# A change to a kernel

A Trainium2 kernel in raw Bass. Each change is traced through the code before it is run; then its result is given, and at the end why.

## The inputs

The reference program's inputs, by name, type and shape:

~~~text
x: float32 [8, 512, 256]
ctx_1024: float32 [8, 512, 256]
mask_1x1xSxS2_bk0: bool [1, 1, 512, 512]
L0_attn_Wq_down: float32 [256, 1024]
L0_attn_Wk_down: float32 [256, 1024]
L0_attn_Wv_down: float32 [256, 1024]
L0_attn_Wq_up_c: float32 [64, 8]
L0_attn_Wq_up_e: float32 [64, 8]
L0_attn_Wk_up_c: float32 [64, 8]
L0_attn_Wk_up_e: float32 [64, 8]
L0_attn_Wv_up: float32 [64, 16]
L0_attn_Wc: float32 [256, 256]
L0_xattn_w_q: float32 [256, 256]
L0_xattn_b_q: float32 [256]
L0_xattn_w_k: float32 [256, 256]
L0_xattn_b_k: float32 [256]
L0_xattn_w_v: float32 [256, 256]
L0_xattn_b_v: float32 [256]
L0_xattn_w_o: float32 [256, 256]
L0_xattn_b_o: float32 [256]
L0_ffn_router_w: float32 [256, 8]
L0_ffn_router_b: float32 [8]
L0_ffn_w1: float32 [8, 256, 1024]
L0_ffn_b1: float32 [8, 1024]
L0_ffn_w2: float32 [8, 1024, 256]
L0_ffn_b2: float32 [8, 256]
~~~

## The kernel

This version passes the check below. Parts that the changes do not touch are left out, as marked.

~~~python
import concourse.bass as bass
from concourse import mybir
from contextlib import ExitStack
F32 = mybir.dt.float32
F32R = mybir.dt.float32r
BF16 = mybir.dt.bfloat16
I32 = mybir.dt.int32
U8 = mybir.dt.uint8
ALU = mybir.AluOpType
ACT = mybir.ActivationFunctionType
AX = mybir.AxisListType
P = 128
B, S, C = 8, 512, 256
H, DH = 16, 16
LAT = 64
TT = S // P
KT = C // P
GROUPS, GH = 4, 4
PAIRS = H // 2
TURNS = 2 * B
NG = TURNS * GROUPS
SPAN = 16 * GROUPS
KEY_ROW = 3
SHIFT_ROW = 63
P1_ROWS = 63
ST_ROWS = 64
VW = DH + 1
VROW = H * VW + 16
BIG = float(2 ** 30)
EPS = 1e-5
E_N, DFF, CAP = 8, 1024, 512
NT = B * TT
NTOK = B * S
ROW = C + E_N
AHEAD = 13
ORDER = {"pv": 0, "st": 1, "p1": 2}
M_KINDS = ("xt", "qk", "v", "mt", "og", "ot", "y", "xt3", "lg", "bo")
def is_cross(t):
    return t >= B
def turned_by_vector(s):
    return s[0] == "qk" and s[1] == 0 and s[3] == 1
def pooled(s):
    return s[0] == "qk" and (not is_cross(s[1]) or s[2] == 0) and not turned_by_vector(s)
def high_first(s):
    return s[0] in ("xt", "ot") or (s[0] == "qk" and is_cross(s[1]) and s[2] == 1) or by_scalar(s)
def by_scalar(s):
    return s[0] == "xt3" or (s[0] == "v" and (is_cross(s[1]) or s[1] == 0)) or (s[0] == "qk" and is_cross(s[1]) and s[2] == 0)
def second_reader(s):
    return high_first(s) and not by_scalar(s)
def program():
    at = {}
    def put(u, *step):
        at.setdefault(u, []).append(step)
# ... lines 54 to 70 left out
        far, near, own, after = (SPAN * (t + i) for i in (-2, -1, 0, 1))
# ... lines 72 to 104 left out
    base = SPAN * (B - 2)
# ... lines 106 to 119 left out
def ordinals(steps, of):
    place = {}
    for s in steps:
        if of(s):
            place[s] = len(place)
    return place
STEPS = program()
M = ordinals(STEPS, lambda s: s[0] in M_KINDS)
BY_M = sorted(M, key=M.get)
HI = ordinals(STEPS, high_first)
FREED = ordinals([s[1:] if s[0] == "rest" else s for s in STEPS if not (s[0] in M_KINDS and second_reader(s))],
                 lambda s: s[0] in M_KINDS and not by_scalar(s))
PO = ordinals(STEPS, pooled)
def attention(nc, x_in, x1, x_out, table, dram, ident, identb, logits):
    ctx = ExitStack()
    with ctx:
        def sb(n, shape, dt):
            return ctx.enter_context(nc.sbuf_tensor(n, shape, dt))
        def sem(n):
            return ctx.enter_context(nc.semaphore(n))
# ... lines 140 to 181 left out
        zero = sb("zero", [P, 1], F32)
# ... lines 183 to 197 left out
        ps_p1 = ctx.enter_context(nc.psum_tensor("ps_p1", [P, 3, S], F32))
        ps_st = ctx.enter_context(nc.psum_tensor("ps_st", [P, 2, S], F32))
        ps_o = ctx.enter_context(nc.psum_tensor("ps_o", [P, S], F32))
        ps_m = ctx.enter_context(nc.psum_tensor("ps_m", [P, 2, S], F32))
# ... lines 202 to 256 left out
        STACK_DMAS = 12
        MASK_LINKS = 9
        x_v = [a.rearrange("(b t p) c -> b p t c", b=B, p=P) for a in (x_in, x1, x_out, table)]
        key_dram = nc.dram_tensor("key_mask", [1, S], F32).ap()
        def width(g, kt):
            return 0 if is_cross(g // GROUPS) else kt * P
        def keys_of(g, qt):
            return S if is_cross(g // GROUPS) else (qt + 1) * P
        def p1_tile(n):
            return n % 2, n // 2 % TT, n // 8
        def evicted(engine, s):
            if by_scalar(s):
                engine.wait_ge(h_done, HI[s] + 1)
            else:
                engine.wait_ge(m_free, FREED[s] + 1)
        def rope_of(s):
            return rope2 if PO[s] in (1, 3, 5) else rope
        def m_bank(s):
            return ps_m[:, M[s] % 2, :]
        turned = [ps_st[:, 0, :], ps_st[:, 1, :], ps_o[:, :]]
        def head_order(w):
            return w.rearrange("p (r d j) -> p r d j", r=2, d=DH)
        def head_from(bank):
            return bank.rearrange("p (j r d) -> p r d j", r=2, d=DH)
# ... lines 281 to 283 left out
            def xload(t):
                if t > 0:
                    sp.wait_ge(xn_ready, t)
                if is_cross(t):
                    sp.wait_ge(stored, 16 * (t - B + 1))
                sp.dma_start(xin[:, :, :], x_v[t // B][t % B]).then_inc(x_loaded, 16)
# ... lines 290 to 399 left out
            def link(ins):
                chain[0] += 1
                ins.then_inc(pool_chain, 1)
                pool.wait_ge(pool_chain, chain[0])
            def deviation(i):
                v, y, a = (lnw[:, i, k, :] for k in range(3))
                link(nc.gpsimd.tensor_scalar(out=v, in0=mv[:, i, :, 1], scalar1=1.0, scalar2=EPS, op0=ALU.mult, op1=ALU.add))
                link(nc.gpsimd.tensor_tensor(out=y, in0=v, in1=half_neg[:, :], op=ALU.pow))
                link(nc.gpsimd.tensor_tensor(out=a, in0=y, in1=y, op=ALU.mult))
                link(nc.gpsimd.tensor_tensor(out=a, in0=a, in1=v, op=ALU.mult))
                link(nc.gpsimd.tensor_scalar(out=a, in0=a, scalar1=-0.5, scalar2=1.5, op0=ALU.mult, op1=ALU.add))
                link(nc.gpsimd.tensor_tensor(out=y, in0=y, in1=a, op=ALU.mult))
            def normalize(x, i, done):
                for t in range(TT):
                    last = nc.gpsimd.tensor_scalar(out=xn[:, t, :], in0=x[:, t, :], scalar1=mv[:, i, t, 0:1],
                                                   scalar2=lnw[:, i, 1, t:t + 1], op0=ALU.subtract, op1=ALU.mult)
                last.then_inc(done, 1)
            def split(hi, lo, src, done):
                link(nc.gpsimd.tensor_scalar(out=hi, in0=src, scalar1=1.0, scalar2=0.0, op0=ALU.mult, op1=ALU.add))
                nc.gpsimd.tensor_tensor(out=lo, in0=src, in1=hi.bitcast(F32), op=ALU.subtract).then_inc(done, 1)
# ... lines 420 to 506 left out
            def fold(i):
                pe.wait_ge(down_loaded[i], 16)
                for half in range(2):
                    for j in range(4):
                        pair = 4 * half + j
                        last = nc.tensor.matmul(ps_p1[32 * j:32 * j + 32, i, half * C:(half + 1) * C], up[:, i, :],
                                                down[i][:, pair * C:(pair + 1) * C], start=True, stop=True)
                last.then_inc(prep_mm, 1)
            def turn_weights(i):
                pe.wait_ge(prep_raw, i + 1)
                for ct in range(KT):
                    for half in range(2):
                        at = ct * C + half * P
                        last = nc.tensor.transpose(turned[i][:, at:at + P], folded[i][:, half * C + ct * P:half * C + ct * P + P], ident[:, :])
                last.then_inc(prep_turned, 1)
            def three(out, w, wsl, x_h, x_l, xsl, x_first):
                n = 0
                for kt in range(KT):
                    for wp, xp in ((0, x_h), (0, x_l), (1, x_h)):
                        a, c = w(wp, kt)[:, wsl], xp[:, kt, xsl]
                        last = nc.tensor.matmul(out, c if x_first else a, a if x_first else c,
                                                start=(n == 0), stop=(n == 3 * KT - 1))
                        n += 1
                return last
            def keep_busy(bank, n):
                for _ in range(n):
                    nc.tensor.matmul(bank, identb[:, :], lower_t[:, 0, :], start=True, stop=True)
# ... lines 534 to 712 left out
            def clear(buf):
                for rows, value, done in ((kst, zero, kst_zero), (qst, unit, qst_ones)):
                    for half in range(2):
                        nc.scalar.activation(rows[:, buf, 4 * half:4 * half + 4, :], value[:, :].unsqueeze(2).to_broadcast([P, 4, S]),
                                             ACT.Copy).then_inc(done, 1)
            def raw(i):
                act.wait_ge(prep_mm, i + 1)
                nc.scalar.activation(folded[i], ps_p1[:, i, :], ACT.Copy).then_inc(prep_raw, 1)
            def high_qk(i):
                act.wait_ge(prep_turned, i + 1)
                for ct in range(KT):
                    last = nc.scalar.activation(head_order(wqk[:, 0, i, ct, :]), head_from(turned[i][:, ct * C:(ct + 1) * C]), ACT.Copy)
                last.then_inc(prep_hi, 1)
# ... lines 726 to 807 left out
        def _(dve):
            chain = [0]
            def link(ins):
                chain[0] += 1
                ins.then_inc(dve_chain, 1)
                dve.wait_ge(dve_chain, chain[0])
            links = [0]
            def mask_link(ins, waits=True):
                links[0] += 1
                ins.then_inc(mask_chain, 1)
                if waits:
                    dve.wait_ge(mask_chain, links[0])
            def run(steps):
                for s in steps:
# ... lines 822 to 923 left out
                    elif kind == "lg":
                        at = (s[1] - B) * TT + 2 * s[2]
                        nc.vector.tensor_tensor(out=logits[:, at:at + 2, :], in0=bank[:, 0:2 * E_N].rearrange("p (t e) -> p t e", e=E_N),
                                                in1=rb[:, :].unsqueeze(1).to_broadcast([P, 2, E_N]), op=ALU.add).then_inc(m_free, 1)
                    elif kind == "mt":
                        if s[1] > 0:
# ... lines 930 to 952 left out
            def low_qk(i):
                dve.wait_ge(prep_hi, i + 1)
                for ct in range(KT):
                    last = nc.vector.tensor_tensor(out=head_order(wqk[:, 1, i, ct, :]), in0=head_from(turned[i][:, ct * C:(ct + 1) * C]),
                                                   in1=head_order(wqk[:, 0, i, ct, :]).bitcast(F32), op=ALU.subtract)
                last.then_inc(prep_lo, 1)
# ... lines 959 to 982 left out
            nc.vector.tensor_tensor(out=wv[:, 1, :, :], in0=turned[2].rearrange("p (a c) -> p a c", a=KT),
                                    in1=wv[:, 0, :, :].bitcast(F32), op=ALU.subtract).then_inc(prep_lo, 1)
            run(STEPS[second:third])
            dve.wait_ge(small_loaded, 80)
            run(STEPS[third:fourth])
            dve.wait_ge(prep_hi, 4)
            nc.vector.tensor_tensor(out=wo[:, 1, :, :], in0=wc_raw.rearrange("p (a c) -> p a c", a=KT),
                                    in1=wo[:, 0, :, :].bitcast(F32), op=ALU.subtract).then_inc(prep_lo, 1)
            dve.wait_ge(mask_mm, 3)
            mask_link(nc.vector.tensor_copy(key_mask, ps_o[0:1, :]), False)
            run(STEPS[fourth:])
def mixture(nc, out, table, logits, dram, ident, identb):
    ctx = ExitStack()
    with ctx:
        def sb(n, shape, dt):
            return ctx.enter_context(nc.sbuf_tensor(f"moe_{n}", shape, dt))
        def sem(n):
            return ctx.enter_context(nc.semaphore(f"moe_{n}"))
        FT = DFF // P
        CT = CAP // P
        HI, LO = 32, 16
        HIGH, LOW, HALF = 8, 7, 0.5
        top = sb("top", [P, NT], F32)
        tot = sb("tot", [P, NT], F32)
        score = sb("score", [P, 2, P], F32)
        ge = sb("ge", [P, 2, 2, P], BF16)
        bits = sb("bits", [P, 2, P], I32)
# ... lines 1010 to 1031 left out
        place_hi = sb("place_hi", [P, E_N, NT], I32)
        place_lo = sb("place_lo", [P, E_N, NT], I32)
        one = sb("one", [P, P], F32)
        before = sb("before", [P, P], BF16)
        own_row = sb("own_row", [P, E_N], BF16)
        same = sb("same", [P, P], BF16)
        same_before = sb("same_before", [P, P], BF16)
        spread = sb("spread", [HI, P], F32)
        quarter = sb("quarter", [P, 4], F32)
        iota = sb("iota", [P, HI], I32)
        tile_no = sb("tile_no", [P, NT], I32)
        part_no = sb("part_no", [P, 1], F32)
        part_i = sb("part_i", [P, 1], I32)
        hot_hi = sb("hot_hi", [P, 2, NT, HI], BF16)
        hot_lo = sb("hot_lo", [P, 2, NT, LO], BF16)
        hot_id = sb("hot_id", [P, 2, NT, 2, LO], BF16)
        id_part = sb("id_part", [HI, 2, LO], F32)
        id_tok = sb("id_tok", [HI, 2, LO], F32)
        id_wide = sb("id_wide", [P, 2, LO], F32)
        ids = sb("ids", [P, E_N, CT], I32)
        w1r = sb("w1r", [P, 2, KT, DFF], F32)
        w2r = sb("w2r", [P, 2, FT, C], F32)
        w1 = sb("w1", [P, 2, 2, KT, DFF], F32R)
        w2 = sb("w2", [P, 2, 2, FT, C], F32R)
        b1 = sb("b1", [P, E_N, FT], F32)
        b2 = sb("b2", [P, E_N, C], F32)
        tok = sb("tok", [P, 2, CT, ROW], F32)
        tok_h = sb("tok_h", [P, 2, KT, CAP], F32R)
        tok_l = sb("tok_l", [P, 2, KT, CAP], F32R)
# ... lines 1061 to 1064 left out
        own = sb("own", [P, 2, CT], F32)
        ps_a = ctx.enter_context(nc.psum_tensor("moe_ps_a", [P, 2, S], F32))
        ps_h = ctx.enter_context(nc.psum_tensor("moe_ps_h", [P, 2, S], F32))
        ps_y = ctx.enter_context(nc.psum_tensor("moe_ps_y", [P, CT, S], F32))
# ... lines 1069 to 1081 left out
        score_turned = sem("score_turned")
        sums_ready = sem("sums_ready")
        begins_ready = sem("begins_ready")
        rank_ready = sem("rank_ready")
        place_turned = sem("place_turned")
        hot_ready = sem("hot_ready")
        id_sum = sem("id_sum")
        id_ready = sem("id_ready")
        id_spread = sem("id_spread")
        ids_ready = sem("ids_ready")
        gathers_begun = sem("gathers_begun")
        first_rows = [sem(f"first_rows_{c}") for c in range(CT)]
        gathered = [sem(f"gathered_{q}") for q in range(2)]
        w_loaded = [sem(f"w_loaded_{q}") for q in range(2)]
        w_high = sem("w_high")
        w_low = sem("w_low")
        t_ready = sem("t_ready")
        own_kept = sem("own_kept")
        t_high = sem("t_high")
        t_free = sem("t_free")
        g_ready = sem("g_ready")
        relu_done = sem("relu_done")
        hid_high = sem("hid_high")
        hid_low = sem("hid_low")
# ... lines 1106 to 1109 left out
        def hid(buf, e, ft):
            if e == E_N - 1 and ft >= 4:
                term = 0 if buf is hid_h else 1
                return w1[:, (e + 1) % 2, term, (ft - 4) // 2, (ft - 4) % 2 * CAP:((ft - 4) % 2 + 1) * CAP]
            return buf[:, (e * FT + ft) % 4, :]
        block = ctx.enter_context(nc.Block())
        @block.sync
        def _(sp):
            sp.dma_start(b1[:, :, :], dram["b1"]).then_inc(in_loaded, 16)
            sp.dma_start(b2[:, :, :], dram["b2"].partition_broadcast(P)).then_inc(in_loaded, 16)
            def weights(e):
                q = e % 2
                if e >= 2:
                    sp.wait_ge(w_high, 4 * (e - 1))
                    sp.wait_ge(w_low, 4 * (e - 1))
                sp.dma_start(w1r[:, q, :, :], dram["w1"][e].rearrange("(k p) f -> p k f", p=P)).then_inc(w_loaded[q], 16)
                sp.dma_start(w2r[:, q, :, :], dram["w2"][e].rearrange("(k p) f -> p k f", p=P)).then_inc(w_loaded[q], 16)
            weights(0)
# ... lines 1128 to 1131 left out
            for e in range(2, E_N):
                weights(e)
            sp.wait_ge(scattered, 16 * CT * E_N)
        @block.gpsimd
        def _(pool):
            n = 0
            for op in (
                lambda: nc.gpsimd.memset(one[:, :], 1.0),
                lambda: nc.gpsimd.memset(before[:, :], 1.0),
                lambda: nc.gpsimd.affine_select(out=before[:, :], in_=before[:, :], compare_op=ALU.is_gt, fill=0.0,
                                                base=0, pattern=[[1, P]], channel_multiplier=-1),
                lambda: nc.gpsimd.iota(iota[:, :], pattern=[[1, HI]], base=0, channel_multiplier=0),
                lambda: nc.gpsimd.iota(tile_no[:, :], pattern=[[1, NT]], base=0, channel_multiplier=0),
                lambda: nc.gpsimd.iota(part_i[:, :], pattern=[[1, 1]], base=0, channel_multiplier=1),
                lambda: nc.gpsimd.tensor_copy(part_no[:, :], part_i[:, :]),
                lambda: nc.gpsimd.memset(spread[:, :], 0.0),
                lambda: nc.gpsimd.affine_select(out=spread[:, :].rearrange("h (k j) -> h k j", j=4), in_=spread[:, :].rearrange("h (k j) -> h k j", j=4),
                                                compare_op=ALU.not_equal, fill=1.0, base=0, pattern=[[-1, HI], [0, 4]], channel_multiplier=1),
            ):
                n += 1
                op().then_inc(pool_chain, 1)
                pool.wait_ge(pool_chain, n)
            pool.sem_inc(consts, 1)
            def gather(e):
                q = e % 2
                pool.wait_ge(ids_ready, e + 1)
                if e >= 2:
                    pool.wait_ge(t_ready, KT * (e - 1))
                    pool.wait_ge(own_kept, e - 1)
                for c in range(CT):
                    nc.gpsimd.indirect_dma_start(out=tok[:, q, c, :], out_offset=None, in_=table[:, :],
                                                 in_offset=bass.IndirectOffsetOnAxis(ap=ids[:, e, c:c + 1], axis=0)
                                                 ).then_inc(gathered[q] if e > 0 else first_rows[c], 16)
            def scatter(e):
                if e > 0:
                    pool.wait_ge(scattered, 16 * CT * e)
                for c in range(CT):
                    pool.wait_ge(weighted, CT * e + (c + 1))
                    nc.gpsimd.indirect_dma_start(out=out[:, :], out_offset=bass.IndirectOffsetOnAxis(ap=ids[:, e, c:c + 1], axis=0),
                                                 in_=part[:, e % 2, c, :], in_offset=None, compute_op=ALU.add).then_inc(scattered, 16)
            pool.wait_ge(scores_stored, 16)
            gather(0)
# ... lines 1174 to 1180 left out
        def _(pe):
# ... lines 1182 to 1186 left out
            for k in range(HIGH + LOW):
# ... lines 1188 to 1192 left out
                pe.wait_ge(cnt_ready, k + 1)
                nc.tensor.matmul(ps_h[:, 0, 1:3], same[:, :], cnt[:, :], start=True, stop=True).then_inc(cnt_sum, 1)
            pe.wait_ge(sums_ready, 1)
            nc.tensor.matmul(ps_h[:, 1, 0:4], same_before[:, :], sums[:, :, :].rearrange("p k h -> p (k h)"), start=True, stop=False)
# ... lines 1197 to 1202 left out
            for h in range(2):
                last = nc.tensor.transpose(ps_a[:, 1, h * P:(h + 1) * P], rank[:, h, :], ident[:, :])
            last.then_inc(place_turned, 1)
            pe.wait_ge(consts, 1)
            def list_ids(e):
                q = e % 2
                pe.wait_ge(hot_ready, e + 1)
                if e > 0:
                    pe.wait_ge(ids_ready, e)
                if e >= 2:
                    pe.wait_ge(t_free, KT * (e - 1))
                for t in range(NT):
                    last = nc.tensor.matmul(ps_a[0:HI, 0, 0:2 * LO], hot_hi[:, q, t, :], hot_id[:, q, t, :, :].rearrange("p a b -> p (a b)"),
                                            start=(t == 0), stop=(t == NT - 1))
                last.then_inc(id_sum, 1)
            def spread_ids(e):
                pe.wait_ge(id_ready, e + 1)
                nc.tensor.matmul(ps_a[:, 0, 64:64 + LO], spread[:, :], id_tok[:, e % 2, :], start=True, stop=True).then_inc(id_spread, 1)
            def turn_first_tokens():
                pe.wait_ge(ids_ready, 2)
                for c in range(CT):
                    pe.wait_ge(first_rows[c], 16)
                    for k in range(KT):
                        last = nc.tensor.transpose(ps_a[:, k, c * P:(c + 1) * P], tok[:, 0, c, k * P:(k + 1) * P], ident[:, :])
                        if c == CT - 1:
                            last.then_inc(t_ready, 1)
            def turn_tokens(e, k):
                q = e % 2
                pe.wait_ge(gathered[q], 16 * CT * (e // 2 + q))
                if k == 0:
                    pe.wait_ge(ids_ready, min(e + 2, E_N))
                pe.wait_ge(t_free, KT * (e - 1) + k + 1)
                for c in range(CT):
                    last = nc.tensor.transpose(ps_a[:, k, c * P:(c + 1) * P], tok[:, q, c, k * P:(k + 1) * P], ident[:, :])
                last.then_inc(t_ready, 1)
            def hidden(e, ft):
                q, i = e % 2, e * FT + ft
                if i >= 2:
                    pe.wait_ge(relu_done, i - 1)
                    pe.wait_ge(hid_high, i - 1)
                n = 0
                for k in range(KT):
                    if ft == 0:
                        pe.wait_ge(t_free, KT * e + k + 1)
                    for wp, xp in ((0, tok_h), (0, tok_l), (1, tok_h)):
                        last = nc.tensor.matmul(ps_h[:, i % 2, :], w1[:, q, wp, k, ft * P:(ft + 1) * P], xp[:, q, k, :],
                                                start=(n == 0), stop=(n == 3 * KT - 1))
                        n += 1
                last.then_inc(g_ready, 1)
            def result(e, ft):
                q, i = e % 2, e * FT + ft
                pe.wait_ge(hid_low, i + 1)
                if ft == 0 and e > 0:
                    pe.wait_ge(weighted, CT * e)
                for c in range(CT):
                    at = slice(c * P, (c + 1) * P)
                    for n, (xp, wp) in enumerate(((hid_h, 0), (hid_h, 1), (hid_l, 0))):
                        last = nc.tensor.matmul(ps_y[:, c, 0:C], hid(xp, e, ft)[:, at], w2[:, q, wp, ft, :],
                                                start=(ft == 0 and n == 0), stop=(ft == FT - 1 and n == 2))
                last.then_inc(y_ready, 1)
            def last_results():
                e = E_N - 1
                q = e % 2
                pe.wait_ge(weighted, CT * e)
                for c in range(CT):
                    at = slice(c * P, (c + 1) * P)
# ... lines 1269 to 1275 left out
            def keep_busy(n):
                for _ in range(n):
                    nc.tensor.matmul(ps_y[:, CT - 1, :], same[:, :], above[:, :, :].rearrange("p h k -> p (h k)").bitcast(BF16),
                                     start=True, stop=True)
            list_ids(0)
            spread_ids(0)
            keep_busy(9)
            list_ids(1)
            spread_ids(1)
            turn_first_tokens()
            keep_busy(2)
            for e in range(E_N - 1):
                pe.wait_ge(w_low, 4 * e + 2)
                for ft in range(FT):
                    hidden(e, ft)
                    if ft == 2:
                        pe.wait_ge(w_low, 4 * e + 4)
                    if ft >= 2:
                        result(e, ft - 2)
                    if e + 2 < E_N and ft == 2:
                        list_ids(e + 2)
# ... lines 1297 to 1301 left out
                result(e, FT - 1)
            pe.wait_ge(w_low, 4 * E_N)
            for ft in range(FT):
                hidden(E_N - 1, ft)
            last_results()
        @block.scalar
        def _(act):
# ... lines 1309 to 1315 left out
            def high_w(e, part):
                q = e % 2
                if part == 0:
                    act.wait_ge(w_loaded[q], 32 * (e // 2 + 1))
                    if e >= 2:
                        act.wait_ge(y_ready, FT * (e - 1))
                if part < 2:
                    nc.scalar.activation(w1[:, q, 0, part, :], w1r[:, q, part, :], ACT.Copy).then_inc(w_high, 1)
                else:
                    at = slice((part - 2) * FT // 2, (part - 1) * FT // 2)
                    nc.scalar.activation(w2[:, q, 0, at, :], w2r[:, q, at, :], ACT.Copy).then_inc(w_high, 1)
            def high_tokens(e, k):
                act.wait_ge(t_ready, KT * e + (k + 1))
                nc.scalar.activation(tok_h[:, e % 2, k, :], ps_a[:, k, :], ACT.Copy).then_inc(t_high, 1)
            for part in range(4):
                high_w(0, part)
            act.wait_ge(in_loaded, 32)
            for k in range(KT):
                high_tokens(0, k)
            for e in range(E_N):
                for ft in range(FT):
                    i = e * FT + ft
                    act.wait_ge(g_ready, i + 1)
                    if i >= 2:
                        act.wait_ge(hid_low, i - 1)
                    nc.scalar.activation(relu[:, i % 2, :], ps_h[:, i % 2, :], ACT.Relu, bias=b1[:, e, ft:ft + 1]).then_inc(relu_done, 1)
                    if i >= 4:
                        act.wait_ge(y_ready, min(i - 3, (E_N - 1) * FT))
                    nc.scalar.activation(hid(hid_h, e, ft), ps_h[:, i % 2, :], ACT.Relu, bias=b1[:, e, ft:ft + 1]).then_inc(hid_high, 1)
                    if e + 1 < E_N and 1 <= ft <= 4:
                        high_w(e + 1, ft - 1)
# ... lines 1347 to 1349 left out
        def _(dve):
            n = [0]
            def link(ins):
                n[0] += 1
                ins.then_inc(dve_chain, 1)
                dve.wait_ge(dve_chain, n[0])
            link(nc.vector.tensor_reduce(top[:, :], logits[:, :, :], AX.X, ALU.max))
            nc.vector.tensor_tensor(out=logits[:, :, :], in0=logits[:, :, :], in1=top[:, :].unsqueeze(2).to_broadcast([P, NT, E_N]),
                                    op=ALU.subtract).then_inc(exp_in, 1)
            with nc.allow_low_precision("zeros and ones"):
                link(nc.vector.tensor_reduce(own_row[:, :], identb[:, :].rearrange("p (t e) -> p e t", e=E_N), AX.X, ALU.max))
            link(nc.vector.tensor_copy(same[:, :].rearrange("p (t e) -> p t e", e=E_N), own_row[:, :].unsqueeze(1).to_broadcast([P, P // E_N, E_N])))
            nc.vector.memset(half_all[:, :], float(NT * P // 2 // (P // E_N)))
            nc.vector.tensor_scalar(out=same_half[:, :], in0=same[:, :], scalar1=-HALF, scalar2=None, op0=ALU.mult).then_inc(same_ready, 1)
            dve.wait_ge(exp_out, 1)
            link(nc.vector.tensor_reduce(tot[:, :], logits[:, :, :], AX.X, ALU.add))
# ... lines 1366 to 1421 left out
                        last = nc.vector.tensor_scalar(out=flags[:, h, :], in0=score[:, h, :], scalar1=limit, scalar2=0.0,
                                                       op0=op, op1=ALU.add, accum_out=sums[:, i, h:h + 1])
            dve.wait_ge(consts, 1)
            link(last)
            link(nc.vector.tensor_tensor(out=same_before[:, :], in0=same[:, :], in1=before[:, :], op=ALU.mult))
            dve.sem_inc(sums_ready, 1)
            link(nc.vector.tensor_reduce(quarter[:, :], ident[:, :].rearrange("p (k j) -> p j k", j=4), AX.X, ALU.max))
            dve.wait_ge(begins_ready, 1)
            nc.vector.tensor_scalar(out=need[:, :], in0=ps_h[:, 0, 0:1], scalar1=-1.0, scalar2=float(CAP), op0=ALU.mult, op1=ALU.add)
            link(nc.vector.tensor_copy(begins[:, :, :], ps_h[:, 1, 0:4].rearrange("p (k h) -> p k h", k=2)))
            for i, (up, flags) in enumerate(((up_tied, tied), (up_above, above))):
                for h in range(2):
                    last = nc.vector.tensor_tensor_scan(out=up[:, h, :], data0=one[:, :], data1=flags[:, h, :],
# ... lines 1435 to 1443 left out
            def places(some):
                link(nc.vector.tensor_scalar(out=place[:, some, :], in0=ps_a[:, 1, 0:2 * P].rearrange("p (t e) -> p e t", e=E_N)[:, some, :],
                                             scalar1=-1.0, scalar2=None, op0=ALU.add))
                link(nc.vector.tensor_scalar(out=place_hi[:, some, :], in0=place[:, some, :], scalar1=4, scalar2=None, op0=ALU.arith_shift_right))
                link(nc.vector.tensor_scalar(out=place_lo[:, some, :], in0=place[:, some, :], scalar1=LO - 1, scalar2=None, op0=ALU.bitwise_and))
            places(slice(0, 1))
            def one_hots(e):
                q = e % 2
                if e >= 2:
                    dve.wait_ge(id_sum, e - 1)
                hi, lo = (v[:, e, :].unsqueeze(2) for v in (place_hi, place_lo))
                nc.vector.tensor_tensor(out=hot_hi[:, q, :, :], in0=hi.to_broadcast([P, NT, HI]),
                                        in1=iota[:, :].unsqueeze(1).to_broadcast([P, NT, HI]), op=ALU.is_equal)
                link(nc.vector.tensor_tensor(out=hot_lo[:, q, :, :], in0=lo.to_broadcast([P, NT, LO]),
                                             in1=iota[:, 0:LO].unsqueeze(1).to_broadcast([P, NT, LO]), op=ALU.is_equal))
                nc.vector.tensor_tensor(out=hot_id[:, q, :, 0, :], in0=hot_lo[:, q, :, :],
                                        in1=tile_no[:, :].unsqueeze(2).to_broadcast([P, NT, LO]), op=ALU.mult)
                nc.vector.tensor_scalar(out=hot_id[:, q, :, 1, :], in0=hot_lo[:, q, :, :], scalar1=part_no[:, 0:1], scalar2=None,
                                        op0=ALU.mult).then_inc(hot_ready, 1)
            def take_ids(e):
                q = e % 2
                dve.wait_ge(id_sum, e + 1)
                link(nc.vector.tensor_copy(id_part[:, q, :], ps_a[0:HI, 0, LO:2 * LO]))
                nc.vector.scalar_tensor_tensor(out=id_tok[:, q, :], in0=ps_a[0:HI, 0, 0:LO], scalar=float(P), in1=id_part[:, q, :],
                                               op0=ALU.mult, op1=ALU.add).then_inc(id_ready, 1)
            def column_ids(e):
                q = e % 2
                dve.wait_ge(id_spread, e + 1)
                link(nc.vector.tensor_tensor(out=id_wide[:, q, :].rearrange("p (j c) -> p j c", j=4),
                                             in0=ps_a[:, 0, 64:64 + LO].rearrange("p (j c) -> p j c", j=4),
                                             in1=quarter[:, :].unsqueeze(2).to_broadcast([P, 4, 4]), op=ALU.mult))
                with nc.allow_low_precision("one of four is not zero"):
                    nc.vector.tensor_reduce(ids[:, e, :], id_wide[:, q, :].rearrange("p (j c) -> p c j", j=4), AX.X,
                                            ALU.add).then_inc(ids_ready, 1)
            def low_w(e, part):
                q = e % 2
                dve.wait_ge(w_high, 4 * e + part + 1)
                if part < 2:
                    out_, raw, hi = w1[:, q, 1, part, :], w1r[:, q, part, :], w1[:, q, 0, part, :]
                else:
                    at = slice((part - 2) * FT // 2, (part - 1) * FT // 2)
                    out_, raw, hi = w2[:, q, 1, at, :], w2r[:, q, at, :], w2[:, q, 0, at, :]
                nc.vector.tensor_tensor(out=out_, in0=raw, in1=hi.bitcast(F32), op=ALU.subtract).then_inc(w_low, 1)
            def low_tokens(e, k):
                dve.wait_ge(t_high, KT * e + (k + 1))
                if k == 0:
                    nc.vector.tensor_copy(own[:, e % 2, :], tok[:, e % 2, :, C + e]).then_inc(own_kept, 1)
                nc.vector.tensor_tensor(out=tok_l[:, e % 2, k, :], in0=ps_a[:, k, :], in1=tok_h[:, e % 2, k, :].bitcast(F32),
                                        op=ALU.subtract).then_inc(t_free, 1)
            def weigh_bias(e, c):
                if c == 0:
                    dve.wait_ge(own_kept, e + 1)
                    if e >= 2:
                        dve.wait_ge(scattered, 16 * CT * (e - 1))
                last = nc.vector.tensor_scalar(out=part[:, e % 2, c, :], in0=b2[:, e, :], scalar1=own[:, e % 2, c:c + 1],
                                               scalar2=None, op0=ALU.mult)
                if c == CT - 1:
                    link(last)
            dve.wait_ge(in_loaded, 32)
            one_hots(0)
            take_ids(0)
            column_ids(0)
            places(slice(1, E_N))
            one_hots(1)
            take_ids(1)
            column_ids(1)
            dve.wait_ge(gathers_begun, 1)
            for half in range(2):
                low_w(0, half)
            for k in range(KT):
                low_tokens(0, k)
            for half in range(2, 4):
                low_w(0, half)
            for e in range(E_N):
                for ft in range(FT):
                    i = e * FT + ft
                    dve.wait_ge(relu_done, i + 1)
                    dve.wait_ge(hid_high, i + 1)
                    nc.vector.tensor_tensor(out=hid(hid_l, e, ft), in0=relu[:, i % 2, :], in1=hid(hid_h, e, ft).bitcast(F32),
                                            op=ALU.subtract).then_inc(hid_low, 1)
                    if e == 0 and ft == 0:
                        one_hots(2)
# ... lines 1526 to 1550 left out
    def arr(k):
        return np.asarray(inputs[k])
    def stack_order(w):
        v = w.reshape(w.shape[:-1] + (PAIRS, 2, DH))
        n = v.ndim
        return v.transpose(tuple(range(n - 3)) + (n - 2, n - 1, n - 3)).reshape(w.shape)
# ... lines 1557 to 1580 left out
def decoder_layer(nc, dram, out):
    with ExitStack() as ctx:
        ident = ctx.enter_context(nc.sbuf_tensor("ident", [P, P], F32))
        identb = ctx.enter_context(nc.sbuf_tensor("identb", [P, P], BF16))
        logits = ctx.enter_context(nc.sbuf_tensor("logits", [P, NT, E_N], F32))
        made = ctx.enter_context(nc.semaphore("ident_made"))
        with nc.Block() as block:
            @block.gpsimd
            def _(pool):
                nc.gpsimd.memset(ident[:, :], 0.0).then_inc(made, 1)
                nc.gpsimd.memset(identb[:, :], 0.0).then_inc(made, 1)
                pool.wait_ge(made, 2)
                for t in (ident, identb):
                    nc.gpsimd.affine_select(out=t[:, :], in_=t[:, :], compare_op=ALU.not_equal, fill=1.0, base=0,
                                            pattern=[[-1, P]], channel_multiplier=1).then_inc(made, 1)
                pool.wait_ge(made, 4)
        x1 = nc.dram_tensor("x_after_self", [NTOK, C], F32).ap()
        table = nc.dram_tensor("rows_with_scores", [NTOK, ROW], F32).ap()
        attention(nc, dram["x"], x1, out, table, dram, ident, identb, logits)
        mixture(nc, out, table, logits, dram, ident, identb)
def kernel(**inputs):
# ... lines 1602 to 1606 left out
    for name, a in layout(inputs).items():
        arrays[f"in_{name}_dram"] = a
        dram[name] = nc.dram_tensor(f"in_{name}_dram", a.shape, mybir.dt.from_np(a.dtype), kind="ExternalInput").ap()
    out = nc.dram_tensor("out_dram", [NTOK, C], F32, kind="ExternalOutput").ap()
# ... lines 1611 to 1614 left out
~~~

## The check

Each version is built for the chip and then run in the instruction-level simulator with its race detector on. The run must end, and the outputs must be finite and agree with the reference within bounds. A version can fail by a data race, a semaphore race, a deadlock, NaN or inf, wrong values, a read of memory that it has not written, or a refusal by the build. The simulator fills memory that was never written with NaN and refuses most reads of bytes that still belong to an earlier tile. The race detector takes semaphore waits and drains, with what follows from them, as order. Queue order serves between TensorE's matmuls and transposes, except in the row-tile case below; on another engine it does not order a compute instruction's write after an earlier compute instruction's read, whatever the distance. It also counts as data races, when nothing orders them, two engines on one PSUM bank and 32-partition quadrant, reads included; two matmuls from different row tiles of one tiling mode into one bank and quadrant; and two Pool instructions in which different Q7 cores both read or both write the same 16 partitions, the cores being counted from each operand's start partition. A wait on an engine's compute instruction covers its earlier compute instructions. Most reads of SBUF or PSUM bytes last written under another tensor's name are refused, padding included.

## Change 1, to the kernel above

~~~diff
--- before.py
+++ after.py
@@ -1000,7 +1000,7 @@
             return ctx.enter_context(nc.semaphore(f"moe_{n}"))
         FT = DFF // P
         CT = CAP // P
-        HI, LO = 32, 16
+        HI, LO, LT = 32, 16, 4
         HIGH, LOW, HALF = 8, 7, 0.5
         top = sb("top", [P, NT], F32)
         tot = sb("tot", [P, NT], F32)
@@ -1036,8 +1036,8 @@
         own_row = sb("own_row", [P, E_N], BF16)
         same = sb("same", [P, P], BF16)
         same_before = sb("same_before", [P, P], BF16)
-        spread = sb("spread", [HI, P], F32)
-        quarter = sb("quarter", [P, 4], F32)
+        spread = sb("spread", [P, LT, P], BF16)
+        quarter = sb("quarter", [P, 2, 4], F32)
         iota = sb("iota", [P, HI], I32)
         tile_no = sb("tile_no", [P, NT], I32)
         part_no = sb("part_no", [P, 1], F32)
@@ -1045,9 +1045,8 @@
         hot_hi = sb("hot_hi", [P, 2, NT, HI], BF16)
         hot_lo = sb("hot_lo", [P, 2, NT, LO], BF16)
         hot_id = sb("hot_id", [P, 2, NT, 2, LO], BF16)
-        id_part = sb("id_part", [HI, 2, LO], F32)
-        id_tok = sb("id_tok", [HI, 2, LO], F32)
-        id_wide = sb("id_wide", [P, 2, LO], F32)
+        id_tok = sb("id_tok", [P, 2, LT, 2 * LO], BF16)
+        id_wide = sb("id_wide", [P, 2, 2 * LO], F32)
         ids = sb("ids", [P, E_N, CT], I32)
         w1r = sb("w1r", [P, 2, KT, DFF], F32)
         w2r = sb("w2r", [P, 2, FT, C], F32)
@@ -1085,6 +1084,9 @@
         rank_ready = sem("rank_ready")
         place_turned = sem("place_turned")
         hot_ready = sem("hot_ready")
+        lo_first = sem("lo_first")
+        part_first = sem("part_first")
+        hot_half = sem("hot_half")
         id_sum = sem("id_sum")
         id_ready = sem("id_ready")
         id_spread = sem("id_spread")
@@ -1144,9 +1146,10 @@
                 lambda: nc.gpsimd.iota(tile_no[:, :], pattern=[[1, NT]], base=0, channel_multiplier=0),
                 lambda: nc.gpsimd.iota(part_i[:, :], pattern=[[1, 1]], base=0, channel_multiplier=1),
                 lambda: nc.gpsimd.tensor_copy(part_no[:, :], part_i[:, :]),
-                lambda: nc.gpsimd.memset(spread[:, :], 0.0),
-                lambda: nc.gpsimd.affine_select(out=spread[:, :].rearrange("h (k j) -> h k j", j=4), in_=spread[:, :].rearrange("h (k j) -> h k j", j=4),
-                                                compare_op=ALU.not_equal, fill=1.0, base=0, pattern=[[-1, HI], [0, 4]], channel_multiplier=1),
+                lambda: nc.gpsimd.memset(spread[:, :, :], 0.0),
+                lambda: nc.gpsimd.affine_select(out=spread[:, :, :].rearrange("h b (k j) -> h (b k) j", j=4),
+                                                in_=spread[:, :, :].rearrange("h b (k j) -> h (b k) j", j=4),
+                                                compare_op=ALU.not_equal, fill=1.0, base=0, pattern=[[-1, LT * HI], [0, 4]], channel_multiplier=1),
             ):
                 n += 1
                 op().then_inc(pool_chain, 1)
@@ -1206,26 +1209,36 @@
             pe.wait_ge(consts, 1)
             def list_ids(e):
                 q = e % 2
-                pe.wait_ge(hot_ready, e + 1)
+                if e == 0:
+                    pe.wait_ge(part_first, 1)
+                    pe.wait_ge(hot_half, 1)
+                else:
+                    pe.wait_ge(hot_ready, e + 1)
                 if e > 0:
                     pe.wait_ge(ids_ready, e)
                 if e >= 2:
                     pe.wait_ge(t_free, KT * (e - 1))
-                for t in range(NT):
-                    last = nc.tensor.matmul(ps_a[0:HI, 0, 0:2 * LO], hot_hi[:, q, t, :], hot_id[:, q, t, :, :].rearrange("p a b -> p (a b)"),
-                                            start=(t == 0), stop=(t == NT - 1))
+                for t in range(0, NT, LT):
+                    if e == 0 and t == NT // 2:
+                        pe.wait_ge(hot_ready, 1)
+                    last = nc.tensor.matmul(ps_a[:, 0, 0:P], hot_hi[:, q, t:t + LT, :].rearrange("p t h -> p (t h)"),
+                                            hot_id[:, q, t:t + LT, :, :].rearrange("p t a b -> p (t a b)"),
+                                            start=(t == 0), stop=(t == NT - LT))
                 last.then_inc(id_sum, 1)
             def spread_ids(e):
                 pe.wait_ge(id_ready, e + 1)
-                nc.tensor.matmul(ps_a[:, 0, 64:64 + LO], spread[:, :], id_tok[:, e % 2, :], start=True, stop=True).then_inc(id_spread, 1)
+                for b in range(LT):
+                    last = nc.tensor.matmul(ps_a[:, 0, P:P + 2 * LO], spread[:, b, :], id_tok[:, e % 2, b, :], start=(b == 0), stop=(b == LT - 1))
+                last.then_inc(id_spread, 1)
             def turn_first_tokens():
                 pe.wait_ge(ids_ready, 2)
                 for c in range(CT):
                     pe.wait_ge(first_rows[c], 16)
+                    half, at = c // 2, c % 2 * P
                     for k in range(KT):
-                        last = nc.tensor.transpose(ps_a[:, k, c * P:(c + 1) * P], tok[:, 0, c, k * P:(k + 1) * P], ident[:, :])
-                        if c == CT - 1:
-                            last.then_inc(t_ready, 1)
+                        last = nc.tensor.transpose(ps_a[:, half, k * 2 * P + at:k * 2 * P + at + P], tok[:, 0, c, k * P:(k + 1) * P], ident[:, :])
+                    if c % 2 == 1:
+                        last.then_inc(t_ready, 1)
             def turn_tokens(e, k):
                 q = e % 2
                 pe.wait_ge(gathered[q], 16 * CT * (e // 2 + q))
@@ -1249,6 +1262,25 @@
                                                 start=(n == 0), stop=(n == 3 * KT - 1))
                         n += 1
                 last.then_inc(g_ready, 1)
+            def first_hidden():
+                for half in range(2):
+                    at = slice(half * CAP // 2, (half + 1) * CAP // 2)
+                    for ft in range(2):
+                        n = 0
+                        for wp, xp in ((0, tok_h), (1, tok_h), (0, tok_l)):
+                            for k in range(KT):
+                                if k == 0 and ft == 0:
+                                    if xp is tok_l:
+                                        pe.wait_ge(t_free, half + 1)
+                                    else:
+                                        pe.wait_ge(t_high, half + 1)
+                                if wp == 1:
+                                    pe.wait_ge(w_low, k + 1)
+                                last = nc.tensor.matmul(ps_h[:, ft, at], w1[:, 0, wp, k, ft * P:(ft + 1) * P], xp[:, 0, k, at],
+                                                        start=(n == 0), stop=(n == 3 * KT - 1))
+                                n += 1
+                        if half == 1:
+                            last.then_inc(g_ready, 1)
             def result(e, ft):
                 q, i = e % 2, e * FT + ft
                 pe.wait_ge(hid_low, i + 1)
@@ -1284,10 +1316,14 @@
             spread_ids(1)
             turn_first_tokens()
             keep_busy(2)
+            pe.wait_ge(w_high, 2)
+            first_hidden()
             for e in range(E_N - 1):
-                pe.wait_ge(w_low, 4 * e + 2)
+                if e > 0:
+                    pe.wait_ge(w_low, 4 * e + 2)
                 for ft in range(FT):
-                    hidden(e, ft)
+                    if e > 0 or ft >= 2:
+                        hidden(e, ft)
                     if ft == 2:
                         pe.wait_ge(w_low, 4 * e + 4)
                     if ft >= 2:
@@ -1330,8 +1366,12 @@
             for part in range(4):
                 high_w(0, part)
             act.wait_ge(in_loaded, 32)
-            for k in range(KT):
-                high_tokens(0, k)
+            act.wait_ge(lo_first, 1)
+            nc.scalar.activation(hot_id[:, 0, :, 1, :], hot_lo[:, 0, :, :], ACT.Copy, scale=part_no[:, 0:1]).then_inc(part_first, 1)
+            for half in range(2):
+                act.wait_ge(t_ready, half + 1)
+                nc.scalar.activation(tok_h[:, 0, :, half * 2 * P:(half + 1) * 2 * P], ps_a[:, half, :].rearrange("p (k t) -> p k t", k=KT),
+                                     ACT.Copy).then_inc(t_high, 1)
             for e in range(E_N):
                 for ft in range(FT):
                     i = e * FT + ft
@@ -1425,7 +1465,8 @@
             link(last)
             link(nc.vector.tensor_tensor(out=same_before[:, :], in0=same[:, :], in1=before[:, :], op=ALU.mult))
             dve.sem_inc(sums_ready, 1)
-            link(nc.vector.tensor_reduce(quarter[:, :], ident[:, :].rearrange("p (k j) -> p j k", j=4), AX.X, ALU.max))
+            link(nc.vector.tensor_reduce(quarter[:, 1, :], ident[:, :].rearrange("p (k j) -> p j k", j=4), AX.X, ALU.max))
+            nc.vector.tensor_scalar(out=quarter[:, 0, :], in0=quarter[:, 1, :], scalar1=float(P), scalar2=None, op0=ALU.mult)
             dve.wait_ge(begins_ready, 1)
             nc.vector.tensor_scalar(out=need[:, :], in0=ps_h[:, 0, 0:1], scalar1=-1.0, scalar2=float(CAP), op0=ALU.mult, op1=ALU.add)
             link(nc.vector.tensor_copy(begins[:, :, :], ps_h[:, 1, 0:4].rearrange("p (k h) -> p k h", k=2)))
@@ -1460,20 +1501,29 @@
                                         in1=tile_no[:, :].unsqueeze(2).to_broadcast([P, NT, LO]), op=ALU.mult)
                 nc.vector.tensor_scalar(out=hot_id[:, q, :, 1, :], in0=hot_lo[:, q, :, :], scalar1=part_no[:, 0:1], scalar2=None,
                                         op0=ALU.mult).then_inc(hot_ready, 1)
+            def first_one_hots():
+                hi, lo = (v[:, 0, :].unsqueeze(2) for v in (place_hi, place_lo))
+                nc.vector.tensor_tensor(out=hot_lo[:, 0, :, :], in0=lo.to_broadcast([P, NT, LO]),
+                                        in1=iota[:, 0:LO].unsqueeze(1).to_broadcast([P, NT, LO]), op=ALU.is_equal).then_inc(lo_first, 1)
+                dve.wait_ge(lo_first, 1)
+                nc.vector.tensor_tensor(out=hot_id[:, 0, :, 0, :], in0=hot_lo[:, 0, :, :],
+                                        in1=tile_no[:, :].unsqueeze(2).to_broadcast([P, NT, LO]), op=ALU.mult)
+                for half, done in enumerate((hot_half, hot_ready)):
+                    at = slice(half * NT // 2, (half + 1) * NT // 2)
+                    nc.vector.tensor_tensor(out=hot_hi[:, 0, at, :], in0=hi[:, at, :].to_broadcast([P, NT // 2, HI]),
+                                            in1=iota[:, :].unsqueeze(1).to_broadcast([P, NT // 2, HI]), op=ALU.is_equal).then_inc(done, 1)
             def take_ids(e):
                 q = e % 2
                 dve.wait_ge(id_sum, e + 1)
-                link(nc.vector.tensor_copy(id_part[:, q, :], ps_a[0:HI, 0, LO:2 * LO]))
-                nc.vector.scalar_tensor_tensor(out=id_tok[:, q, :], in0=ps_a[0:HI, 0, 0:LO], scalar=float(P), in1=id_part[:, q, :],
-                                               op0=ALU.mult, op1=ALU.add).then_inc(id_ready, 1)
+                nc.vector.tensor_copy(id_tok[:, q, :, :], ps_a[:, 0, 0:P].rearrange("p (b a) -> p b a", b=LT)).then_inc(id_ready, 1)
             def column_ids(e):
                 q = e % 2
                 dve.wait_ge(id_spread, e + 1)
-                link(nc.vector.tensor_tensor(out=id_wide[:, q, :].rearrange("p (j c) -> p j c", j=4),
-                                             in0=ps_a[:, 0, 64:64 + LO].rearrange("p (j c) -> p j c", j=4),
-                                             in1=quarter[:, :].unsqueeze(2).to_broadcast([P, 4, 4]), op=ALU.mult))
-                with nc.allow_low_precision("one of four is not zero"):
-                    nc.vector.tensor_reduce(ids[:, e, :], id_wide[:, q, :].rearrange("p (j c) -> p c j", j=4), AX.X,
+                link(nc.vector.tensor_tensor(out=id_wide[:, q, :].rearrange("p (j c) -> p j c", j=8),
+                                             in0=ps_a[:, 0, P:P + 2 * LO].rearrange("p (j c) -> p j c", j=8),
+                                             in1=quarter[:, :, :].rearrange("p a j -> p (a j)").unsqueeze(2).to_broadcast([P, 8, 4]), op=ALU.mult))
+                with nc.allow_low_precision("a tile's number times 128 and a row's number in it"):
+                    nc.vector.tensor_reduce(ids[:, e, :], id_wide[:, q, :].rearrange("p (j c) -> p c j", j=8), AX.X,
                                             ALU.add).then_inc(ids_ready, 1)
             def low_w(e, part):
                 q = e % 2
@@ -1500,7 +1550,7 @@
                 if c == CT - 1:
                     link(last)
             dve.wait_ge(in_loaded, 32)
-            one_hots(0)
+            first_one_hots()
             take_ids(0)
             column_ids(0)
             places(slice(1, E_N))
@@ -1510,8 +1560,12 @@
             dve.wait_ge(gathers_begun, 1)
             for half in range(2):
                 low_w(0, half)
-            for k in range(KT):
-                low_tokens(0, k)
+            for half in range(2):
+                at = slice(half * 2 * P, (half + 1) * 2 * P)
+                dve.wait_ge(t_high, half + 1)
+                nc.vector.tensor_tensor(out=tok_l[:, 0, :, at], in0=ps_a[:, half, :].rearrange("p (k t) -> p k t", k=KT),
+                                        in1=tok_h[:, 0, :, at].bitcast(F32), op=ALU.subtract).then_inc(t_free, 1)
+            nc.vector.tensor_copy(own[:, 0, :], tok[:, 0, :, C]).then_inc(own_kept, 1)
             for half in range(2, 4):
                 low_w(0, half)
             for e in range(E_N):
~~~

### Trace

1. Hunks in diff order.
- LT=4 is added.
- `spread` becomes [P,4,128] BF16, `quarter` [P,2,4], `id_tok` [P,2,4,32] BF16, `id_wide` [P,2,32]; `id_part` goes.
- Semaphores `lo_first`, `part_first` and `hot_half` are added.
- Pool builds the larger `spread`.
- `list_ids` takes four tiles per matmul into `ps_a[:, 0, 0:P]`; `spread_ids` runs four matmuls into columns 128:160.
- `turn_first_tokens` puts one token half in each bank.
- `first_hidden` replaces `hidden(0,0)` and `hidden(0,1)`.
- ACT makes half of `hot_id` and rounds `tok_h` by halves.
- DVE changes `quarter`, gains `first_one_hots`, and changes `take_ids`, `column_ids` and the first low tokens.

2. Do the cross products in `list_ids` spoil the ids? `hot_hi[:, q, t:t + LT, :]` is 128 stationary columns and `hot_id` is 128 moving columns, so the output is 128x128 fp32, 512 B of one bank. Eight trips (t=0,4,...,28) start at 0 and stop at 28. Row b*32+h against column b'*32+a mixes tiles when b differs from b'. `spread[:, b, :]` has a one where partition = 32b+k, in columns 4k..4k+3, and multiplies `id_tok[:, q, b, :]`, which is columns 32b..32b+31. Only blocks b=b' are picked, and summing over b adds all 32 tiles. The off-diagonal blocks are discarded.

3. Does BF16 lose ids? A slot holds one token, so entries are tile numbers up to 31 or partition numbers up to 127, both exact in BF16. `column_ids` views 32 columns as j=8, c=4; index j covers a=0 (tile, `quarter[:, 0]` = 128 or 0) and a=1 (row, `quarter[:, 1]` = 1 or 0). The sum is 128*tile+row at slot 4p+c, as before. Values stay below 4096, exact in fp32.

4. Who orders `quarter[:, 0, :]`? It reads `quarter[:, 1, :]` after `link(...)` of the reduce. Its own write has no wait, but the next `link(nc.vector.tensor_copy(begins...` waits on a later DVE instruction and covers it before `column_ids(0)`.

5. `spread` as built by Pool: `pattern=[[-1, LT * HI], [0, 4]]` gives 128x4 = 512 elements, and (b k) merges because 128 = 32*4. The memset is linked first; `consts` is awaited by PE. Every partition is written.

6. Are the inputs of `list_ids(0)` ordered? DVE writes `hot_lo` (`lo_first`), waits on it, writes `hot_id[..., 0, :]`, then two `hot_hi` halves with `hot_half` and `hot_ready`. The wait on `hot_half` covers the earlier DVE writes. ACT's part is covered by `part_first`. At t=16 PE waits `hot_ready` 1, and tiles 0..15 are complete before that. ACT and DVE write disjoint 32-byte runs of `hot_id`.

7. Is `part_no` safe for ACT to read? Pool wrote it before `consts`; DVE waited on `consts` before issuing the `lo_first` producer, and ACT waits `lo_first`. The Trainium skill's ScalarE page allows a [128,1] scale operand, so the multiply is legal; BF16 goes to SBUF.

8. Could buffer 0 be rewritten early by `one_hots(2)`? It waits `id_sum` 1. PE had waited `part_first`, so ACT's read of `hot_lo` and write of `hot_id` precede it. `hot_ready` counts: 1 from the first, 2 from `one_hots(1)`, matching `list_ids(1)`.

9. PSUM bank 0. `take_ids(0)` reads after `id_sum` 1; `spread_ids(0)` waits `id_ready` 1; `column_ids(0)` reads after `id_spread` 1; `list_ids(1)` waits `ids_ready` 1. The spread's start clears bits in the bank, not data, and the list group is finished and already copied. During `list_ids(1)`, `places(slice(1, E_N))` reads bank 1, a different bank. The `id_tok` buffer is reused after `id_spread` of its last reader has been awaited by DVE.

10. First tokens: c=0,1 go to bank 0 at columns k*256+at, c=2,3 to bank 1. `t_ready` rises at c=1 and c=3, to 2=KT. ACT reads bank 0 while PE fills bank 1; DVE reads bank 0 after `t_high` 1, while ACT may read bank 1. No bank is shared at once. Views [P,2,256] match `tok_h[:, 0, :, at]`. `places` had read bank 1 before `ids_ready` 2, which PE awaits.

11. Is the next use of those banks still guarded, now that `t_free` counts halves? `turn_tokens(1,0)` writes bank 0 after `t_free` 1: half 0 is the whole of bank 0. `turn_tokens(1,1)` writes bank 1 after 2. `list_ids(2)` waits `t_free` 2. All match the new meaning.

12. `first_hidden`, half 0, ft 0: `t_high` 1, two high matmuls; `w_low` 1 and 2 before the low-weight ones; `t_free` 1 before `tok_l`. For ft 1 the same waits already hold. Half 1 asks for 2. `w_high` 2 covers both k of the high weights. The start in half 1 clears bits in a bank whose half-0 group is finished; its data remain, as the PSUM page of the Trainium skill says of `first_mm`. `g_ready` rises only in half 1, so ACT reads bank 0 complete while PE works in bank 1.

13. Does dropping `hidden(0,0)` lose waits? `hidden(0,2)` needs `t_free` 2 and `w_low` 2, both met inside `first_hidden`; it still waits `relu_done` 1 and `hid_high` 1 for bank 0.

14. The `own` copy reads `tok[:, 0, :, C]`. DVE waited `t_high` 2, ACT `t_ready` 2, PE every `first_rows[c]`. `gather(2)` waits `own_kept` 1, so the read precedes the overwrite.

15. Is there a cycle? ACT waits `lo_first`, which DVE gives after `in_loaded`; DVE then waits PE, which needs `part_first`. ACT's weights before that need only `w_loaded`. DVE's `low_w(0, 0)` and `low_w(0, 1)` need `w_high`, given before ACT waits `lo_first`. `gathers_begun` sits in partly unprinted Pool code but depends on ids, not on `first_hidden`. No cycle appears.

16. SBUF growth is 512+16-128+384+128 = 912 B per partition. The total cannot be formed from the printed lines.

17. Nothing found fails. The riskiest new access is `first_hidden` reading half of `tok_l` and `tok_h`; `pe.wait_ge(t_free, half + 1)` and `pe.wait_ge(t_high, half + 1)` close it. The forecast is a pass, with residual doubt in left-out lines and builder treatment of the scaled Copy.

Verdict before the run: it passes the check (chance of passing: 87 in 100).

### Result

The version passed the check.

## Why change 1 passed

A near version failed with a data race:

~~~text
PsumBankConflict: PSUM bank conflict (core 0): Activation READ(moe_ps_a) and the earlier PE WRITE(moe_ps_a) both use PSUM bank 0, partitions 0-31, and nothing orders them: the earlier instruction is PE instruction #5089 and engine Activation is only synchronized with PE instructions through #5085.
Prior Instruction I-23641 :  PE Matmult wait:S[moe_first_rows_3]>=16 out=[dt.float32@moe_ps_a_set+384:[[1024, 128], [1, 128]]] in=[dt.float32@ident_set:[[128, 128], [1, 128]], dt.float32@moe_tok_set+792:[[2112, 128], [1, 128]]] start_tensor_calc=True stop_tensor_calc=True is_transpose=True tile_size=(128, 128) tile_position=(0, 0)  update:S[moe_t_ready]++1
[cut]
~~~

From that version to this one (the hunks that bear on the fault; 2 others are left out):

~~~diff
--- before.py
+++ after.py
@@ -1238,10 +1235,9 @@
                 for c in range(CT):
                     pe.wait_ge(first_rows[c], 16)
+                    half, at = c // 2, c % 2 * P
                     for k in range(KT):
-                        last = nc.tensor.transpose(ps_a[:, k, c * P:(c + 1) * P], tok[:, 0, c, k * P:(k + 1) * P], ident[:, :])
-                        if c == CT // 2 - 1:
-                            last.then_inc(turned_half, 1)
-                        if c == CT - 1:
-                            last.then_inc(t_ready, 1)
+                        last = nc.tensor.transpose(ps_a[:, half, k * 2 * P + at:k * 2 * P + at + P], tok[:, 0, c, k * P:(k + 1) * P], ident[:, :])
+                    if c % 2 == 1:
+                        last.then_inc(t_ready, 1)
             def turn_tokens(e, k):
                 q = e % 2
@@ -1378,10 +1369,8 @@
             act.wait_ge(lo_first, 1)
             nc.scalar.activation(hot_id[:, 0, :, 1, :], hot_lo[:, 0, :, :], ACT.Copy, scale=part_no[:, 0:1]).then_inc(part_first, 1)
-            for k in range(KT):
-                act.wait_ge(turned_half, k + 1)
-                nc.scalar.activation(tok_h[:, 0, k, 0:CAP // 2], ps_a[:, k, 0:CAP // 2], ACT.Copy).then_inc(high_half, 1)
-            for k in range(KT):
-                act.wait_ge(t_ready, k + 1)
-                nc.scalar.activation(tok_h[:, 0, k, CAP // 2:CAP], ps_a[:, k, CAP // 2:CAP], ACT.Copy).then_inc(t_high, 1)
+            for half in range(2):
+                act.wait_ge(t_ready, half + 1)
+                nc.scalar.activation(tok_h[:, 0, :, half * 2 * P:(half + 1) * 2 * P], ps_a[:, half, :].rearrange("p (k t) -> p k t", k=KT),
+                                     ACT.Copy).then_inc(t_high, 1)
             for e in range(E_N):
                 for ft in range(FT):
@@ -1572,12 +1561,9 @@
             for half in range(2):
                 low_w(0, half)
-            for k in range(KT):
-                dve.wait_ge(high_half, k + 1)
-                nc.vector.tensor_tensor(out=tok_l[:, 0, k, 0:CAP // 2], in0=ps_a[:, k, 0:CAP // 2], in1=tok_h[:, 0, k, 0:CAP // 2].bitcast(F32),
-                                        op=ALU.subtract).then_inc(low_half, 1)
-            for k in range(KT):
-                dve.wait_ge(t_high, k + 1)
-                nc.vector.tensor_tensor(out=tok_l[:, 0, k, CAP // 2:CAP], in0=ps_a[:, k, CAP // 2:CAP], in1=tok_h[:, 0, k, CAP // 2:CAP].bitcast(F32),
-                                        op=ALU.subtract).then_inc(t_free, 1)
+            for half in range(2):
+                at = slice(half * 2 * P, (half + 1) * 2 * P)
+                dve.wait_ge(t_high, half + 1)
+                nc.vector.tensor_tensor(out=tok_l[:, 0, :, at], in0=ps_a[:, half, :].rearrange("p (k t) -> p k t", k=KT),
+                                        in1=tok_h[:, 0, :, at].bitcast(F32), op=ALU.subtract).then_inc(t_free, 1)
             nc.vector.tensor_copy(own[:, 0, :], tok[:, 0, :, C]).then_inc(own_kept, 1)
             for half in range(2, 4):
~~~

`turn_first_tokens` is the place that could most easily break: PE still transposes tokens while ACT and DVE read earlier ones from `ps_a`. The deciding rule, from the check and the PSUM skill page, is that two engines on one PSUM bank and quadrant need an order, even at different columns.

In the near version bank `k` held all four token tiles of channel block `k`. `turned_half` rose at `c == CT // 2 - 1`, and ACT then read `ps_a[:, k, 0:CAP // 2]`. PE was still to write tiles 2 and 3 into the same bank.

The message shows this. The write at `moe_ps_a_set+384` is `c` = 3, `k` = 0, in bank 0. It is PE #5089, and ACT is ordered only through #5085. Counting back one transpose at a time puts #5085 at `c` = 1, `k` = 0, the first `turned_half` (likely).

The passing version indexes the bank by `half`: tiles 0 and 1 fill bank 0, tiles 2 and 3 bank 1. `if c % 2 == 1:` with `last.then_inc(t_ready, 1)` follows the last write to that bank. ACT's `act.wait_ge(t_ready, half + 1)` and DVE's `dve.wait_ge(t_high, half + 1)` therefore see a finished bank, and PE moves on in the other.

The trace in hindsight. Step 10 decided it: `c` = 0, 1 go to bank 0, `c` = 2, 3 to bank 1, and `t_ready` rises at `c` = 1 and 3.

Step 9 has one false line, "During `list_ids(1)`, `places(slice(1, E_N))` reads bank 1". DVE finishes `places` before `one_hots(1)`, and `list_ids(1)` waits for `hot_ready` 2 from it, so the two do not overlap. The conclusion stands.

Step 15 rested on left-out Pool code for `gathers_begun`; step 16 could not form the space total. The pass settles both for the build and simulator, along with the doubt over the scaled `ACT.Copy`. A run on the chip: not run.

To carry over. When a change lets ACT or DVE read part of a PSUM tensor before PE has written the rest, map each remaining PE write to its bank and quadrant and check that the semaphore rises after the last write to the bank and quadrant being read, not merely to the columns, or that PE waits for the reader before it writes there again.
